# A change to a kernel

A Trainium2 kernel in raw Bass. Each change is traced through the code before it is run; then its result is given, and at the end why.

## The reference

~~~python
import numpy as np
import jax
import jax.numpy as jnp
def _softmax(x, axis=-1):
    return jax.nn.softmax(x, axis=axis)
def _gelu(x):
    return jax.nn.gelu(x, approximate=True)
def _silu(x):
    return jax.nn.silu(x)
def _sigmoid(x):
    return jax.nn.sigmoid(x)
def _layernorm(x, axis=-1, eps=1e-05):
    m = jnp.mean(x, axis=axis, keepdims=True)
    v = jnp.var(x, axis=axis, keepdims=True)
    return (x - m) / jnp.sqrt(v + eps)
def _scatter_add(tgt, idx, src, axis=0):
    return tgt.at[idx].add(src)
def _segment_sum(src, seg, n):
    return jax.ops.segment_sum(src, seg, n)
kernel_name = 'mk_cond_resid_d1_seqx_r4_7cbe75'
def setup_inputs(seed: int=0):
    np.random.seed(seed)
    _w = jnp.asarray
    def _rec_inputs():
        import jax
        import jax.numpy as jnp
        _rk = jax.random.key(seed)
        x = 7.22e-05 + 1 * jax.random.normal(jax.random.fold_in(_rk, 1), (32, 256, 256), jnp.float32)
        _lenS = 256 - jax.random.randint(jax.random.fold_in(_rk, 7), (32,), 0, max(1, 256 // 4) + 1, jnp.int32)
        _lenS2 = 256 - jax.random.randint(jax.random.fold_in(_rk, 8), (32,), 0, max(1, 256 // 4) + 1, jnp.int32)
        cond_8 = jax.random.uniform(jax.random.fold_in(_rk, 11), (32, 8), jnp.float32, 0.0, 0.999837)
        return (x, cond_8)
    x, cond_8 = _rec_inputs()
    def _L0_cond_setup():
        import jax, jax.numpy as jnp
        import numpy as np
        key = jax.random.key(seed)
        k1, k2, k3, k4, k5 = jax.random.split(key, 5)
        B, N, T, O, G = (32, 64, 256, 256, 8)
        x = jax.random.normal(k1, (B, N, T), dtype=jnp.float32)
        y = jax.random.uniform(k2, (B, G), dtype=jnp.float32)
        weight = jax.random.normal(k3, (G, O, T), dtype=jnp.float32) * (1.0 / np.sqrt(T))
        mask = jax.random.uniform(k4, (O, T), dtype=jnp.float32)
        bias = jax.random.normal(k5, (O,), dtype=jnp.float32)
        return {'x': x, 'y': y, 'weight': weight, 'mask': mask, 'bias': bias}
    _L0_cond_all = _L0_cond_setup()
    _L0_cond_in = {k: v for k, v in _L0_cond_all.items() if k in ('weight', 'mask', 'bias')}
    del _L0_cond_all
    return {'x': x, 'cond_8': cond_8, 'L0_cond_weight': _L0_cond_in['weight'], 'L0_cond_mask': _L0_cond_in['mask'], 'L0_cond_bias': _L0_cond_in['bias']}
def reference(x, cond_8, L0_cond_weight, L0_cond_mask, L0_cond_bias):
    import jax
    import jax.numpy as jnp
    def _L0_cond_ref(x, y, weight, mask, bias):
        import jax, jax.numpy as jnp
        import numpy as np
        masked_w = weight * mask[None, :, :]
        w_bot = jnp.einsum('bg,got->bot', y, masked_w)
        return jnp.einsum('bnt,bot->bno', x, w_bot) + bias
    x = x + _L0_cond_ref(x, cond_8, L0_cond_weight, L0_cond_mask, L0_cond_bias)
    return x
_drawn_inputs = setup_inputs
def setup_inputs(seed=0):
    import zlib
    import numpy as np
    out = dict(_drawn_inputs(seed))
    spreads = {}
    factors = {}
    for name, (base, spread) in spreads.items():
        noise = np.random.default_rng([zlib.crc32(name.encode()), seed]).standard_normal(out[name].shape)
        drawn = base * np.exp(spread * noise) if base else spread * noise
        out[name] = jnp.asarray(drawn.astype(out[name].dtype))
    for name, factor in factors.items():
        out[name] = (out[name] * factor).astype(out[name].dtype)
    return out
~~~

## The kernel

This version passes the check below.

~~~python
from contextlib import ExitStack
import concourse.bass as bass
from concourse import mybir
P = 128
F32 = mybir.dt.float32
F32R = mybir.dt.float32r
BF16 = mybir.dt.bfloat16
ALU = mybir.AluOpType
ACT = mybir.ActivationFunctionType
AX_X = mybir.AxisListType.X
AX_XY = mybir.AxisListType.XY
BANK = 512
TILES = 4
ROWS = P // TILES
XS = 8
OS = 4
TS = 4
WS = 4
QU = 4
WARM = 2
def conditional_residual(nc, x, cond, weight, mask, bias, out):
    B, N, T = x.shape
    G, O, _ = weight.shape
    R = P // G
    RT = R // TILES
    KC = T // P
    J = N // P
    PAIRS = B // 2
    CHUNKS = O // (R * QU)
    UNITS = CHUNKS * KC
    PAIR = 2 * J * T
    RUNS = UNITS * TILES * QU
    SPAN = O // CHUNKS
    assert O == N == T and QU * B * R == 2 * PAIR == 4 * BANK and J * O == BANK
    assert QU * T == PAIR and CHUNKS == OS == TILES == 4 and RUNS * 2 * RT == PAIR == 2 * KC * O
    assert KC == 2 and SPAN * 2 == P and QU * RT * 2 == ROWS and QU * B * RT == BANK
    x_dram = x.rearrange("(i b) (p j) t -> i p b (j t)", b=2, j=J)
    out_dram = out.rearrange("(i b) (p j) o -> i p b (j o)", b=2, j=J)
    weight_dram = weight.rearrange("g (c r q) t -> c r g (q t)", r=R, q=QU)
    mask_dram = mask.rearrange("(c r q) t -> c r (q t)", r=R, q=QU)
    with ExitStack() as ctx:
        def sb(name, shape, dt=F32):
            return ctx.enter_context(nc.sbuf_tensor(name, shape, dt))
        def psum(name, shape):
            return ctx.enter_context(nc.psum_tensor(name, shape, F32))
        def sem(name):
            return ctx.enter_context(nc.semaphore(name))
        w_raw = sb("w_raw", [P, RUNS, B, RT])
        w_hi = sb("w_hi", [P, WS, 2, KC * O], F32R)
        w_lo = sb("w_lo", [P, WS, 2, KC * O], F32R)
        weights = sb("weights", [P, CHUNKS, PAIR])
        y = sb("y", [P, B, RT])
        x_ring = sb("x_ring", [P, XS, PAIR])
        out_ring = sb("out_ring", [P, OS, PAIR])
        xt_hi = sb("xt_hi", [P, TS, KC, 2, J, P], F32R)
        xt_lo = sb("xt_lo", [P, TS, KC, 2, J, P], F32R)
        bias_rows = sb("bias_rows", [P, O])
        bias_wide = sb("bias_wide", [P, 2 * J, O])
        ident = sb("ident", [P, P])
        one_at = sb("one_at", [P, SPAN + P], BF16)
        one_of = sb("one_of", [P, QU, B, RT], BF16)
        firsts = sb("firsts", [P, ROWS])
        cond_rows = sb("cond_rows", [B, G])
        cond_wide = sb("cond_wide", [B, R, G])
        diag = sb("diag", [P, RT])
        slots = psum("slots", [P, 4, PAIR])
        def transposes(i):
            return slots[:, 2 * (i % 2) + 1, :]
        def products(i):
            return slots[:, 2 * (i % 2), :]
        yt_psum = slots[:, 3, 0:B]
        cond_loaded = sem("cond_loaded")
        bias_loaded = sem("bias_loaded")
        bias_widened = sem("bias_widened")
        ident_zeroed = sem("ident_zeroed")
        ident_ready = sem("ident_ready")
        firsts_ready = sem("firsts_ready")
        one_zeroed = sem("one_zeroed")
        one_ready = sem("one_ready")
        cond_widened = sem("cond_widened")
        yt_ready = sem("yt_ready")
        diag_ready = sem("diag_ready")
        y_ready = sem("y_ready")
        first_loaded = [sem(f"first_loaded{h}") for h in range(2)]
        chunk_loaded = [sem(f"chunk_loaded{c}") for c in range(1, CHUNKS)]
        masked_by_dve = sem("masked_by_dve")
        masked_by_pool = sem("masked_by_pool")
        unit_ready = sem("unit_ready")
        raw_by_act = sem("raw_by_act")
        raw_by_dve = sem("raw_by_dve")
        w_hi_ready = sem("w_hi_ready")
        w_lo_first = sem("w_lo_first")
        w_lo_ready = sem("w_lo_ready")
        x_loaded = [sem(f"x_loaded{s}") for s in range(XS)]
        stored = [sem(f"stored{s}") for s in range(OS)]
        transposed = sem("transposed")
        xt_hi_ready = sem("xt_hi_ready")
        xt_lo_ready = sem("xt_lo_ready")
        products_ready = sem("products_ready")
        half_ready = sem("half_ready")
        half_done = sem("half_done")
        evacuated = sem("evacuated")
        block = ctx.enter_context(nc.Block())
        HALF = PAIR // 2
        def raw_slot(u, s):
            flat = w_raw[:].rearrange("p m b r -> p (m b r)")
            return flat[:, (2 * u + s) * PAIR:(2 * u + s + 1) * PAIR]
        def parts(i):
            high, low = (w[:, i % WS].rearrange("p b (m r) -> p m b r", r=RT) for w in (w_hi, w_lo))
            return w_raw[:, :, 2 * i:2 * i + 2, :], high, low
        @block.sync
        def _(sp):
            def load_pair(i):
                sp.dma_start(x_ring[:, i % XS, :].rearrange("p (b f) -> p b f", b=2),
                             x_dram[i]).then_inc(x_loaded[i % XS], 16)
            sp.dma_start(cond_rows[:], cond).then_inc(cond_loaded, 16)
            for h in range(2):
                cols = slice(h * HALF, (h + 1) * HALF)
                sp.dma_start(weights[:, 0, cols], weight_dram[0, :, :, cols]).then_inc(first_loaded[h], 16)
            for c in range(1, CHUNKS):
                sp.dma_start(weights[:, c, :], weight_dram[c]).then_inc(chunk_loaded[c - 1], 16)
            load_pair(0)
            load_pair(1)
            sp.dma_start(bias_rows[:], bias.rearrange("(a o) -> a o", a=1).broadcast_to([P, O])).then_inc(bias_loaded, 16)
            for i in range(2, XS):
                load_pair(i)
            for i in range(XS, PAIRS):
                sp.wait_ge(transposed, i - XS + 1)
                load_pair(i)
            for s in range(OS):
                sp.wait_ge(stored[s], 16 * (PAIRS // OS + (s == OS - 1)))
        @block.gpsimd
        def _(pool):
            nc.gpsimd.memset(ident[:], 0.0).then_inc(ident_zeroed, 1)
            pool.wait_ge(ident_zeroed, 1)
            nc.gpsimd.affine_select(out=ident[:], in_=ident[:], compare_op=ALU.not_equal, fill=1.0, base=0,
                                    pattern=[[-1, P]], channel_multiplier=1).then_inc(ident_ready, 1)
            nc.gpsimd.memset(one_at[:], 0.0).then_inc(one_zeroed, 1)
            pool.wait_ge(ident_ready, 1)
            pool.wait_ge(one_zeroed, 1)
            nc.gpsimd.tensor_copy(
                one_at[:, SPAN:2 * SPAN].rearrange("p (i r q) -> p i r q", i=TILES, q=QU),
                ident[:].rearrange("p (i f) -> p i f", i=TILES)[:, :, 0:QU * RT].rearrange("p i (q r) -> p i r q", r=RT),
            ).then_inc(one_ready, 1)
            pool.wait_ge(firsts_ready, 1)
            nc.gpsimd.tensor_copy(
                one_of[:], firsts[:, 0:QU * RT].rearrange("p (q r) -> p q r", r=RT).unsqueeze(2).broadcast_to([P, QU, B, RT]),
            ).then_inc(one_ready, 1)
            pool.wait_ge(chunk_loaded[1], 32)
            nc.gpsimd.tensor_tensor(weights[:, 2, :], weights[:, 2, :], out_ring[:, 2, :],
                                    ALU.mult).then_inc(masked_by_pool, 1)
            pool.wait_ge(bias_loaded, 16)
            nc.gpsimd.tensor_copy(bias_wide[:], bias_rows[:].unsqueeze(1).broadcast_to([P, 2 * J, O])
                                  ).then_inc(bias_widened, 1)
            for i in range(1, PAIRS):
                pool.wait_ge(w_hi_ready, i + 1)
                raw, high, low = parts(i)
                nc.gpsimd.tensor_tensor(low, raw, high.bitcast(F32), ALU.subtract).then_inc(w_lo_ready, 1)
        @block.tensor
        def _(pe):
            def transpose_pair(i):
                if i < 2:
                    pe.wait_ge(raw_by_dve, UNITS - 1 + i)
                else:
                    pe.wait_ge(xt_lo_ready, i - 1)
                pe.wait_ge(x_loaded[i % XS], 16 * (i // XS + 1))
                src = x_ring[:, i % XS, :].rearrange("p (b j t) -> p b j t", b=2, j=J)
                dst = transposes(i).rearrange("p (k b j n) -> p k b j n", k=KC, b=2, j=J)
                for k in range(KC):
                    for b in range(2):
                        for j in range(J):
                            last = nc.tensor.transpose(dst[:, k, b, j, :], src[:, b, j, k * P:(k + 1) * P], ident[:])
                last.then_inc(transposed, 1)
            def weigh_unit(u):
                c, k = u // KC, u % KC
                whole = slots[:, 2 * (u % 2):2 * (u % 2) + 2, :].rearrange("p s f -> p (s f)")
                diagonal = k == c * KC // CHUNKS
                if u >= 2:
                    pe.wait_ge(raw_by_act, u - 1)
                    pe.wait_ge(raw_by_dve, u - 1)
                if k == 0:
                    if c == 0:
                        pe.wait_ge(masked_by_dve, 2)
                    elif c == 1:
                        pe.wait_ge(masked_by_dve, 3)
                    elif c == 2:
                        pe.wait_ge(masked_by_pool, 1)
                    else:
                        pe.wait_ge(masked_by_dve, 4)
                if diagonal:
                    if u == 0:
                        pe.wait_ge(one_ready, 2)
                    at = SPAN * (1 - c % 2)
                    for i in range(TILES):
                        rows = slice(i * ROWS, (i + 1) * ROWS)
                        nc.tensor.matmul(whole[:, i * BANK:(i + 1) * BANK], one_at[rows, at:at + P],
                                         one_of[rows].rearrange("p q b r -> p (q b r)"), start=True, stop=False)
                for q in range(QU):
                    for i in range(TILES):
                        rows = slice(i * ROWS, (i + 1) * ROWS)
                        at = (i * QU + q) * B * RT
                        last = nc.tensor.matmul(whole[:, at:at + B * RT],
                                                weights[rows, c, q * T + k * P:q * T + (k + 1) * P],
                                                y[rows].rearrange("p b r -> p (b r)"), start=not diagonal,
                                                stop=not diagonal or q == QU - 1)
                        if q == QU - 1 and i % 2 == 1:
                            last.then_inc(unit_ready, 1)
            def multiply_pair(i):
                pe.wait_ge(xt_lo_ready, i + 1)
                if i == 0:
                    pe.wait_ge(w_lo_first, 1)
                else:
                    pe.wait_ge(w_lo_ready, i)
                if i >= 2:
                    pe.wait_ge(evacuated, i - 1)
                for b in range(2):
                    for j in range(J):
                        dst = products(i)[:, (b * J + j) * O:(b * J + j + 1) * O]
                        for k in range(KC):
                            high, low = xt_hi[:, i % TS, k, b, j, :], xt_lo[:, i % TS, k, b, j, :]
                            wh, wl = (w[:, i % WS, b].rearrange("p (c k f) -> p k c f", k=KC, f=SPAN)[:, k]
                                      for w in (w_hi, w_lo))
                            nc.tensor.matmul(dst, high, wh, start=(k == 0), stop=False)
                            nc.tensor.matmul(dst, high, wl, start=False, stop=False)
                            last = nc.tensor.matmul(dst, low, wh, start=False, stop=(k == KC - 1))
                    if b == 0 and i == PAIRS - 1:
                        last.then_inc(half_ready, 1)
                last.then_inc(products_ready, 1)
            pe.wait_ge(ident_ready, 1)
            pe.wait_ge(cond_widened, 1)
            nc.tensor.transpose(yt_psum, cond_wide[:].rearrange("b r g -> b (r g)"),
                                ident[0:B, 0:B]).then_inc(yt_ready, 1)
            for _ in range(WARM):
                nc.tensor.matmul(slots[:, 0, 0:P], ident[:], ident[:], start=True, stop=True)
            pe.wait_ge(y_ready, 1)
            for u in range(UNITS):
                weigh_unit(u)
            transpose_pair(0)
            transpose_pair(1)
            multiply_pair(0)
            transpose_pair(2)
            transpose_pair(3)
            for i in range(1, PAIRS):
                multiply_pair(i)
                if i + 3 < PAIRS:
                    transpose_pair(i + 3)
        @block.scalar
        def _(act):
            for h in range(2):
                cols = slice(h * HALF, (h + 1) * HALF)
                act.dma_start(out_ring[:, 0, cols], mask_dram[0, :, cols].unsqueeze(1).broadcast_to([R, G, HALF])
                              ).then_inc(first_loaded[h], 16)
            for c in range(1, CHUNKS):
                act.dma_start(out_ring[:, c, :], mask_dram[c].unsqueeze(1).broadcast_to([R, G, PAIR])
                              ).then_inc(chunk_loaded[c - 1], 16)
            def high_pair(i):
                act.wait_ge(transposed, i + 1)
                if i >= TS:
                    act.wait_ge(products_ready, i - TS + 1)
                nc.scalar.copy(xt_hi[:, i % TS].rearrange("p k b j n -> p (k b j n)"),
                               transposes(i)).then_inc(xt_hi_ready, 1)
            def high_weights(i):
                if i == 0:
                    act.wait_ge(raw_by_act, UNITS)
                    act.wait_ge(raw_by_dve, UNITS)
                if i >= WS:
                    act.wait_ge(products_ready, i - WS + 1)
                raw, high, _ = parts(i)
                nc.scalar.copy(high, raw).then_inc(w_hi_ready, 1)
            def store_pair(i):
                act.wait_ge(evacuated, i + 1)
                act.dma_start(out_dram[i], out_ring[:, i % OS, :].rearrange("p (b f) -> p b f", b=2)
                              ).then_inc(stored[i % OS], 16)
            for u in range(UNITS):
                act.wait_ge(unit_ready, 2 * u + 1)
                nc.scalar.copy(raw_slot(u, 0), slots[:, 2 * (u % 2), :]).then_inc(raw_by_act, 1)
            high_pair(0)
            high_weights(0)
            high_pair(1)
            high_weights(1)
            high_weights(2)
            for i in range(PAIRS - 1):
                if i == 0:
                    high_pair(2)
                if i + 3 < PAIRS:
                    high_pair(i + 3)
                    high_weights(i + 3)
                store_pair(i)
            for b, (done, count) in enumerate(((half_done, 1), (evacuated, PAIRS))):
                act.wait_ge(done, count)
                act.dma_start(out_dram[PAIRS - 1, :, b, :], out_ring[:, OS - 1, b * J * O:(b + 1) * J * O]
                              ).then_inc(stored[OS - 1], 16)
        @block.vector
        def _(dve):
            dve.wait_ge(cond_loaded, 16)
            nc.vector.tensor_copy(cond_wide[:], cond_rows[:].unsqueeze(1).broadcast_to([B, R, G])).then_inc(cond_widened, 1)
            dve.wait_ge(ident_ready, 1)
            nc.vector.tensor_reduce(diag[:], ident[:].rearrange("p (i r g) -> p r i g", i=TILES, r=RT), axis=AX_XY,
                                    op=ALU.add).then_inc(diag_ready, 1)
            nc.vector.tensor_reduce(firsts[:], ident[:].rearrange("p (i f) -> p f i", i=TILES), axis=AX_X,
                                    op=ALU.add).then_inc(firsts_ready, 1)
            dve.wait_ge(diag_ready, 1)
            dve.wait_ge(yt_ready, 1)
            nc.vector.tensor_tensor(y[:], yt_psum.unsqueeze(2).broadcast_to([P, B, RT]),
                                    diag[:].unsqueeze(1).broadcast_to([P, B, RT]), ALU.mult).then_inc(y_ready, 1)
            for h in range(2):
                dve.wait_ge(first_loaded[h], 32)
                cols = slice(h * HALF, (h + 1) * HALF)
                nc.vector.tensor_tensor(weights[:, 0, cols], weights[:, 0, cols], out_ring[:, 0, cols],
                                        ALU.mult).then_inc(masked_by_dve, 1)
            def mask_chunk(c):
                dve.wait_ge(chunk_loaded[c - 1], 32)
                nc.vector.tensor_tensor(weights[:, c, :], weights[:, c, :], out_ring[:, c, :],
                                        ALU.mult).then_inc(masked_by_dve, 1)
            def low_pair(i):
                dve.wait_ge(xt_hi_ready, i + 1)
                high, low = (xt[:, i % TS].rearrange("p k b j n -> p (k b j n)") for xt in (xt_hi, xt_lo))
                nc.vector.tensor_tensor(low, transposes(i), high.bitcast(F32),
                                        ALU.subtract).then_inc(xt_lo_ready, 1)
            def finish(i, lo, hi, done):
                cols = slice(lo * J * O, hi * J * O)
                if i >= OS:
                    dve.wait_ge(stored[i % OS], 16 * (i // OS))
                result = out_ring[:, i % OS, cols].rearrange("p (a r q) -> p a r q", r=RT, q=QU)
                offset = bias_wide[:].rearrange("p a o -> p (a o)")[:, cols].rearrange("p (a r q) -> p a r q", r=RT, q=QU)
                nc.vector.tensor_tensor(result, products(i)[:, cols].rearrange("p (a q r) -> p a r q", r=RT, q=QU),
                                        offset, ALU.add).then_inc(done, 1)
            for u in range(UNITS):
                if u == 1:
                    mask_chunk(1)
                if u == 4:
                    mask_chunk(3)
                dve.wait_ge(unit_ready, 2 * u + 2)
                nc.vector.tensor_copy(raw_slot(u, 1), slots[:, 2 * (u % 2) + 1, :]).then_inc(raw_by_dve, 1)
            low_pair(0)
            dve.wait_ge(w_hi_ready, 1)
            raw, high, low = parts(0)
            nc.vector.tensor_tensor(low, raw, high.bitcast(F32), ALU.subtract).then_inc(w_lo_first, 1)
            low_pair(1)
            dve.wait_ge(bias_widened, 1)
            dve.wait_ge(masked_by_pool, 1)
            for i in range(PAIRS - 1):
                dve.wait_ge(products_ready, i + 1)
                finish(i, 0, 2, evacuated)
                if i == 0:
                    low_pair(2)
                if i + 3 < PAIRS:
                    low_pair(i + 3)
            dve.wait_ge(half_ready, 1)
            finish(PAIRS - 1, 0, 1, half_done)
            dve.wait_ge(products_ready, PAIRS)
            finish(PAIRS - 1, 1, 2, evacuated)
_INS = ["x", "cond_8", "L0_cond_weight", "L0_cond_mask", "L0_cond_bias"]
def kernel(**inputs):
    import numpy as np
    import concourse.bacc as bacc
    from concourse.bass_utils import run_bass_kernel_spmd
    nc = bacc.Bacc("TRN2", target_bir_lowering=False, num_devices=1)
    arrays, args = {}, []
    for name in _INS:
        a = np.ascontiguousarray(inputs[name])
        arrays[f"in_{name}"] = a
        args.append(nc.dram_tensor(f"in_{name}", a.shape, mybir.dt.from_np(a.dtype), kind="ExternalInput").ap())
    shape = inputs["x"].shape
    out = nc.dram_tensor("out", shape, F32, kind="ExternalOutput").ap()
    conditional_residual(nc, *args, out)
    result = run_bass_kernel_spmd(nc, [arrays], core_ids=[0])
    return result.results[0]["out"]
~~~

## The check

Each version is built for the chip and then run in the instruction-level simulator with its race detector on. The run must end, and the outputs must be finite and agree with the reference within bounds. A version can fail by a data race, a semaphore race, a deadlock, NaN or inf, wrong values, a read of memory that it has not written, or a refusal by the build. The simulator fills memory that was never written with NaN and refuses most reads of bytes that still belong to an earlier tile.

## Change 1, to the kernel above

~~~diff
--- before.py
+++ after.py
@@ -8,36 +8,35 @@
 ALU = mybir.AluOpType
 ACT = mybir.ActivationFunctionType
 AX_X = mybir.AxisListType.X
-AX_XY = mybir.AxisListType.XY
+B, N, T, O, G = 32, 256, 256, 256, 8
 BANK = 512
 TILES = 4
 ROWS = P // TILES
+RT = ROWS // G
+R = TILES * RT
+QU = 4
+KC = T // P
+HO = O // P
+SPAN = R * QU
+CHUNKS = O // SPAN
+UNITS = CHUNKS * KC
+PAIRS = B // 2
+PAIR = 2 * N * KC
+HALF = PAIR // 2
+BY_SPREAD = 2
 XS = 8
 OS = 4
 TS = 4
 WS = 4
-QU = 4
-WARM = 2
-def conditional_residual(nc, x, cond, weight, mask, bias, out):
-    B, N, T = x.shape
-    G, O, _ = weight.shape
-    R = P // G
-    RT = R // TILES
-    KC = T // P
-    J = N // P
-    PAIRS = B // 2
-    CHUNKS = O // (R * QU)
-    UNITS = CHUNKS * KC
-    PAIR = 2 * J * T
-    RUNS = UNITS * TILES * QU
-    SPAN = O // CHUNKS
-    assert O == N == T and QU * B * R == 2 * PAIR == 4 * BANK and J * O == BANK
-    assert QU * T == PAIR and CHUNKS == OS == TILES == 4 and RUNS * 2 * RT == PAIR == 2 * KC * O
-    assert KC == 2 and SPAN * 2 == P and QU * RT * 2 == ROWS and QU * B * RT == BANK
-    x_dram = x.rearrange("(i b) (p j) t -> i p b (j t)", b=2, j=J)
-    out_dram = out.rearrange("(i b) (p j) o -> i p b (j o)", b=2, j=J)
-    weight_dram = weight.rearrange("g (c r q) t -> c r g (q t)", r=R, q=QU)
-    mask_dram = mask.rearrange("(c r q) t -> c r (q t)", r=R, q=QU)
+SLOTS = 4
+WARM = 8
+AT_SPREAD = T
+AT_Y = AT_SPREAD + BY_SPREAD * P
+AT_BIAS = AT_Y + B * RT
+FRONT = AT_BIAS + HO
+def conditional_residual(nc, x, front, weight, mask, out):
+    assert QU * T == PAIR and O == N == T and QU * B * RT == BANK and R * BY_SPREAD == ROWS
+    assert SPAN * 2 == P and QU * RT * 2 == ROWS and KC == HO == BY_SPREAD == 2 and TILES == QU
     with ExitStack() as ctx:
         def sb(name, shape, dt=F32):
             return ctx.enter_context(nc.sbuf_tensor(name, shape, dt))
@@ -45,88 +44,84 @@
             return ctx.enter_context(nc.psum_tensor(name, shape, F32))
         def sem(name):
             return ctx.enter_context(nc.semaphore(name))
-        w_raw = sb("w_raw", [P, RUNS, B, RT])
+        w_raw = sb("w_raw", [P, KC * O, B])
         w_hi = sb("w_hi", [P, WS, 2, KC * O], F32R)
         w_lo = sb("w_lo", [P, WS, 2, KC * O], F32R)
         weights = sb("weights", [P, CHUNKS, PAIR])
-        y = sb("y", [P, B, RT])
+        first = sb("first", [P, FRONT])
         x_ring = sb("x_ring", [P, XS, PAIR])
+        x_hi = sb("x_hi", [P, TS, PAIR], F32R)
+        x_lo = sb("x_lo", [P, TS, PAIR], F32R)
         out_ring = sb("out_ring", [P, OS, PAIR])
-        xt_hi = sb("xt_hi", [P, TS, KC, 2, J, P], F32R)
-        xt_lo = sb("xt_lo", [P, TS, KC, 2, J, P], F32R)
-        bias_rows = sb("bias_rows", [P, O])
-        bias_wide = sb("bias_wide", [P, 2 * J, O])
+        zeros = sb("zeros", [P, P])
         ident = sb("ident", [P, P])
         one_at = sb("one_at", [P, SPAN + P], BF16)
-        one_of = sb("one_of", [P, QU, B, RT], BF16)
+        one_of = sb("one_of", [P, QU * RT, B], BF16)
         firsts = sb("firsts", [P, ROWS])
-        cond_rows = sb("cond_rows", [B, G])
-        cond_wide = sb("cond_wide", [B, R, G])
-        diag = sb("diag", [P, RT])
-        slots = psum("slots", [P, 4, PAIR])
-        def transposes(i):
-            return slots[:, 2 * (i % 2) + 1, :]
-        def products(i):
-            return slots[:, 2 * (i % 2), :]
-        yt_psum = slots[:, 3, 0:B]
-        cond_loaded = sem("cond_loaded")
-        bias_loaded = sem("bias_loaded")
-        bias_widened = sem("bias_widened")
+        slots = psum("slots", [P, SLOTS, PAIR])
+        y = first[:, AT_Y:AT_Y + B * RT]
+        def bias(h):
+            return first[:, AT_BIAS + h:AT_BIAS + h + 1]
+        front_loaded = sem("front_loaded")
+        zeroed = sem("zeroed")
         ident_zeroed = sem("ident_zeroed")
         ident_ready = sem("ident_ready")
         firsts_ready = sem("firsts_ready")
         one_zeroed = sem("one_zeroed")
         one_ready = sem("one_ready")
-        cond_widened = sem("cond_widened")
-        yt_ready = sem("yt_ready")
-        diag_ready = sem("diag_ready")
-        y_ready = sem("y_ready")
         first_loaded = [sem(f"first_loaded{h}") for h in range(2)]
         chunk_loaded = [sem(f"chunk_loaded{c}") for c in range(1, CHUNKS)]
+        mask_spread = sem("mask_spread")
         masked_by_dve = sem("masked_by_dve")
         masked_by_pool = sem("masked_by_pool")
         unit_ready = sem("unit_ready")
         raw_by_act = sem("raw_by_act")
         raw_by_dve = sem("raw_by_dve")
-        w_hi_ready = sem("w_hi_ready")
-        w_lo_first = sem("w_lo_first")
-        w_lo_ready = sem("w_lo_ready")
         x_loaded = [sem(f"x_loaded{s}") for s in range(XS)]
         stored = [sem(f"stored{s}") for s in range(OS)]
-        transposed = sem("transposed")
-        xt_hi_ready = sem("xt_hi_ready")
-        xt_lo_ready = sem("xt_lo_ready")
+        x_hi_first = sem("x_hi_first")
+        x_lo_first = sem("x_lo_first")
+        x_hi_ready = sem("x_hi_ready")
+        x_lo_ready = sem("x_lo_ready")
+        w_hi_ready = sem("w_hi_ready")
+        w_lo_ready = sem("w_lo_ready")
         products_ready = sem("products_ready")
-        half_ready = sem("half_ready")
-        half_done = sem("half_done")
-        evacuated = sem("evacuated")
+        evacuated = [sem(f"evacuated{h}") for h in range(HO)]
         block = ctx.enter_context(nc.Block())
-        HALF = PAIR // 2
         def raw_slot(u, s):
-            flat = w_raw[:].rearrange("p m b r -> p (m b r)")
-            return flat[:, (2 * u + s) * PAIR:(2 * u + s + 1) * PAIR]
-        def parts(i):
-            high, low = (w[:, i % WS].rearrange("p b (m r) -> p m b r", r=RT) for w in (w_hi, w_lo))
-            return w_raw[:, :, 2 * i:2 * i + 2, :], high, low
+            at = 2 * ((u % KC) * CHUNKS + u // KC) + s
+            return w_raw[:].rearrange("p m b -> p (m b)")[:, at * PAIR:(at + 1) * PAIR]
+        def raw_pair(i):
+            return w_raw[:, :, 2 * i:2 * i + 2].rearrange("p m b -> p b m")
         @block.sync
         def _(sp):
             def load_pair(i):
-                sp.dma_start(x_ring[:, i % XS, :].rearrange("p (b f) -> p b f", b=2),
-                             x_dram[i]).then_inc(x_loaded[i % XS], 16)
-            sp.dma_start(cond_rows[:], cond).then_inc(cond_loaded, 16)
-            for h in range(2):
-                cols = slice(h * HALF, (h + 1) * HALF)
-                sp.dma_start(weights[:, 0, cols], weight_dram[0, :, :, cols]).then_inc(first_loaded[h], 16)
+                sp.dma_start(x_ring[:, i % XS, :], x[i]).then_inc(x_loaded[i % XS], 16)
+            def store_half(i, h):
+                sp.wait_ge(evacuated[h], i + 1)
+                sp.dma_start(out[i, :, h * HALF:(h + 1) * HALF], out_ring[:, i % OS, h * HALF:(h + 1) * HALF]
+                             ).then_inc(stored[i % OS], 16)
+            sp.dma_start(first[:], front).then_inc(front_loaded, 16)
             for c in range(1, CHUNKS):
-                sp.dma_start(weights[:, c, :], weight_dram[c]).then_inc(chunk_loaded[c - 1], 16)
-            load_pair(0)
-            load_pair(1)
-            sp.dma_start(bias_rows[:], bias.rearrange("(a o) -> a o", a=1).broadcast_to([P, O])).then_inc(bias_loaded, 16)
-            for i in range(2, XS):
+                sp.dma_start(weights[:, c, :], weight[c]).then_inc(chunk_loaded[c - 1], 16)
+                if c >= BY_SPREAD:
+                    sp.dma_start(out_ring[:, c, :], mask[c - BY_SPREAD]).then_inc(chunk_loaded[c - 1], 16)
+            for i in range(XS):
                 load_pair(i)
-            for i in range(XS, PAIRS):
-                sp.wait_ge(transposed, i - XS + 1)
-                load_pair(i)
+            for i in range(PAIRS - 1):
+                if i + XS < PAIRS:
+                    if i == 0:
+                        sp.wait_ge(products_ready, HO)
+                    elif i == 1:
+                        sp.wait_ge(x_lo_first, 1)
+                    else:
+                        sp.wait_ge(x_lo_ready, i - 1)
+                    load_pair(i + XS)
+                sp.wait_ge(evacuated[0], i + 1)
+                sp.wait_ge(evacuated[1], i + 1)
+                sp.dma_start(out[i], out_ring[:, i % OS, :]).then_inc(stored[i % OS], 16)
+            store_half(PAIRS - 1, 0)
+            store_half(PAIRS - 1, 1)
             for s in range(OS):
                 sp.wait_ge(stored[s], 16 * (PAIRS // OS + (s == OS - 1)))
         @block.gpsimd
@@ -139,38 +134,34 @@
             pool.wait_ge(ident_ready, 1)
             pool.wait_ge(one_zeroed, 1)
             nc.gpsimd.tensor_copy(
-                one_at[:, SPAN:2 * SPAN].rearrange("p (i r q) -> p i r q", i=TILES, q=QU),
-                ident[:].rearrange("p (i f) -> p i f", i=TILES)[:, :, 0:QU * RT].rearrange("p i (q r) -> p i r q", r=RT),
+                one_at[:, SPAN:2 * SPAN].rearrange("p (i f) -> p i f", i=TILES),
+                ident[:].rearrange("p (i f) -> p i f", i=TILES)[:, :, 0:QU * RT],
             ).then_inc(one_ready, 1)
             pool.wait_ge(firsts_ready, 1)
             nc.gpsimd.tensor_copy(
-                one_of[:], firsts[:, 0:QU * RT].rearrange("p (q r) -> p q r", r=RT).unsqueeze(2).broadcast_to([P, QU, B, RT]),
+                one_of[:], firsts[:, 0:QU * RT].unsqueeze(2).broadcast_to([P, QU * RT, B]),
             ).then_inc(one_ready, 1)
-            pool.wait_ge(chunk_loaded[1], 32)
-            nc.gpsimd.tensor_tensor(weights[:, 2, :], weights[:, 2, :], out_ring[:, 2, :],
-                                    ALU.mult).then_inc(masked_by_pool, 1)
-            pool.wait_ge(bias_loaded, 16)
-            nc.gpsimd.tensor_copy(bias_wide[:], bias_rows[:].unsqueeze(1).broadcast_to([P, 2 * J, O])
-                                  ).then_inc(bias_widened, 1)
-            for i in range(1, PAIRS):
-                pool.wait_ge(w_hi_ready, i + 1)
-                raw, high, low = parts(i)
-                nc.gpsimd.tensor_tensor(low, raw, high.bitcast(F32), ALU.subtract).then_inc(w_lo_ready, 1)
+            for c in range(BY_SPREAD, CHUNKS):
+                pool.wait_ge(chunk_loaded[c - 1], 32)
+                nc.gpsimd.tensor_tensor(weights[:, c, :], weights[:, c, :], out_ring[:, c, :],
+                                        ALU.mult).then_inc(masked_by_pool, 1)
+            pool.wait_ge(x_loaded[1], 16)
+            nc.gpsimd.tensor_copy(x_hi[:, 1, :], x_ring[:, 1, :]).then_inc(x_hi_first, 1)
+            pool.wait_ge(x_hi_first, 1)
+            nc.gpsimd.tensor_tensor(x_lo[:, 1, :], x_ring[:, 1, :], x_hi[:, 1, :].bitcast(F32),
+                                    ALU.subtract).then_inc(x_lo_first, 1)
         @block.tensor
         def _(pe):
-            def transpose_pair(i):
-                if i < 2:
-                    pe.wait_ge(raw_by_dve, UNITS - 1 + i)
-                else:
-                    pe.wait_ge(xt_lo_ready, i - 1)
-                pe.wait_ge(x_loaded[i % XS], 16 * (i // XS + 1))
-                src = x_ring[:, i % XS, :].rearrange("p (b j t) -> p b j t", b=2, j=J)
-                dst = transposes(i).rearrange("p (k b j n) -> p k b j n", k=KC, b=2, j=J)
-                for k in range(KC):
-                    for b in range(2):
-                        for j in range(J):
-                            last = nc.tensor.transpose(dst[:, k, b, j, :], src[:, b, j, k * P:(k + 1) * P], ident[:])
-                last.then_inc(transposed, 1)
+            def spread_masks():
+                pe.wait_ge(front_loaded, 16)
+                for n in range(BY_SPREAD):
+                    for i in range(TILES):
+                        c = (i + n) % BY_SPREAD
+                        rows = slice(i * ROWS, (i + 1) * ROWS)
+                        last = nc.tensor.matmul(slots[:, 2 + c, i * T:(i + 1) * T],
+                                                first[rows, AT_SPREAD + c * P:AT_SPREAD + (c + 1) * P],
+                                                first[rows, 0:T], start=True, stop=True)
+                last.then_inc(mask_spread, 1)
             def weigh_unit(u):
                 c, k = u // KC, u % KC
                 whole = slots[:, 2 * (u % 2):2 * (u % 2) + 2, :].rearrange("p s f -> p (s f)")
@@ -178,191 +169,176 @@
                 if u >= 2:
                     pe.wait_ge(raw_by_act, u - 1)
                     pe.wait_ge(raw_by_dve, u - 1)
-                if k == 0:
-                    if c == 0:
-                        pe.wait_ge(masked_by_dve, 2)
-                    elif c == 1:
-                        pe.wait_ge(masked_by_dve, 3)
-                    elif c == 2:
-                        pe.wait_ge(masked_by_pool, 1)
-                    else:
-                        pe.wait_ge(masked_by_dve, 4)
+                if u == 1 or u == 2:
+                    pe.wait_ge(masked_by_dve, 3)
+                if c >= BY_SPREAD and k == 0:
+                    pe.wait_ge(masked_by_pool, c - BY_SPREAD + 1)
+                for q in range(QU):
+                    if u == 0 and q % 2 == 0:
+                        pe.wait_ge(masked_by_dve, q // 2 + 1)
+                    for i in range(TILES):
+                        rows = slice(i * ROWS, (i + 1) * ROWS)
+                        at = (i * QU + q) * B * RT
+                        last = nc.tensor.matmul(whole[:, at:at + B * RT],
+                                                weights[rows, c, q * T + k * P:q * T + (k + 1) * P],
+                                                y[rows], start=True, stop=not diagonal)
+                        if not diagonal and q == QU - 1 and i % 2 == 1:
+                            last.then_inc(unit_ready, 1)
                 if diagonal:
                     if u == 0:
                         pe.wait_ge(one_ready, 2)
                     at = SPAN * (1 - c % 2)
                     for i in range(TILES):
                         rows = slice(i * ROWS, (i + 1) * ROWS)
-                        nc.tensor.matmul(whole[:, i * BANK:(i + 1) * BANK], one_at[rows, at:at + P],
-                                         one_of[rows].rearrange("p q b r -> p (q b r)"), start=True, stop=False)
-                for q in range(QU):
-                    for i in range(TILES):
-                        rows = slice(i * ROWS, (i + 1) * ROWS)
-                        at = (i * QU + q) * B * RT
-                        last = nc.tensor.matmul(whole[:, at:at + B * RT],
-                                                weights[rows, c, q * T + k * P:q * T + (k + 1) * P],
-                                                y[rows].rearrange("p b r -> p (b r)"), start=not diagonal,
-                                                stop=not diagonal or q == QU - 1)
-                        if q == QU - 1 and i % 2 == 1:
+                        last = nc.tensor.matmul(whole[:, i * BANK:(i + 1) * BANK], one_at[rows, at:at + P],
+                                                one_of[rows].rearrange("p m b -> p (m b)"), start=False, stop=True)
+                        if i % 2 == 1:
                             last.then_inc(unit_ready, 1)
             def multiply_pair(i):
-                pe.wait_ge(xt_lo_ready, i + 1)
-                if i == 0:
-                    pe.wait_ge(w_lo_first, 1)
+                if i >= SLOTS:
+                    pe.wait_ge(evacuated[0], i - SLOTS + 1)
+                    pe.wait_ge(evacuated[1], i - SLOTS + 1)
+                if i == 1:
+                    pe.wait_ge(x_lo_first, 1)
                 else:
-                    pe.wait_ge(w_lo_ready, i)
-                if i >= 2:
-                    pe.wait_ge(evacuated, i - 1)
-                for b in range(2):
-                    for j in range(J):
-                        dst = products(i)[:, (b * J + j) * O:(b * J + j + 1) * O]
+                    pe.wait_ge(x_lo_ready, i - 1)
+                pe.wait_ge(w_lo_ready, i)
+                for h in range(HO):
+                    for b in range(2):
+                        dst = slots[:, i % SLOTS, h * HALF + b * N:h * HALF + (b + 1) * N]
                         for k in range(KC):
-                            high, low = xt_hi[:, i % TS, k, b, j, :], xt_lo[:, i % TS, k, b, j, :]
-                            wh, wl = (w[:, i % WS, b].rearrange("p (c k f) -> p k c f", k=KC, f=SPAN)[:, k]
-                                      for w in (w_hi, w_lo))
-                            nc.tensor.matmul(dst, high, wh, start=(k == 0), stop=False)
-                            nc.tensor.matmul(dst, high, wl, start=False, stop=False)
-                            last = nc.tensor.matmul(dst, low, wh, start=False, stop=(k == KC - 1))
-                    if b == 0 and i == PAIRS - 1:
-                        last.then_inc(half_ready, 1)
-                last.then_inc(products_ready, 1)
-            pe.wait_ge(ident_ready, 1)
-            pe.wait_ge(cond_widened, 1)
-            nc.tensor.transpose(yt_psum, cond_wide[:].rearrange("b r g -> b (r g)"),
-                                ident[0:B, 0:B]).then_inc(yt_ready, 1)
+                            wh, wl = (w[:, i % WS, b, k * O + h * P:k * O + (h + 1) * P] for w in (w_hi, w_lo))
+                            xh, xl = (v[:, i % TS, (k * 2 + b) * N:(k * 2 + b + 1) * N] for v in (x_hi, x_lo))
+                            nc.tensor.matmul(dst, wh, xh, start=(k == 0), stop=False)
+                            nc.tensor.matmul(dst, wh, xl, start=False, stop=False)
+                            last = nc.tensor.matmul(dst, wl, xh, start=False, stop=(k == KC - 1))
+                    last.then_inc(products_ready, 1)
+            pe.wait_ge(zeroed, 1)
             for _ in range(WARM):
-                nc.tensor.matmul(slots[:, 0, 0:P], ident[:], ident[:], start=True, stop=True)
-            pe.wait_ge(y_ready, 1)
+                nc.tensor.matmul(slots[:, 0, 0:P], zeros[:], zeros[:], start=True, stop=True)
+            spread_masks()
             for u in range(UNITS):
                 weigh_unit(u)
-            transpose_pair(0)
-            transpose_pair(1)
-            multiply_pair(0)
-            transpose_pair(2)
-            transpose_pair(3)
+            pe.wait_ge(raw_by_act, UNITS)
+            pe.wait_ge(raw_by_dve, UNITS)
+            pe.wait_ge(x_loaded[0], 16)
+            for h in range(HO):
+                for b in range(2):
+                    for k in range(KC):
+                        last = nc.tensor.matmul(slots[:, 0, h * HALF + b * N:h * HALF + (b + 1) * N],
+                                                w_raw[:, k * O + h * P:k * O + (h + 1) * P, b],
+                                                x_ring[:, 0, (k * 2 + b) * N:(k * 2 + b + 1) * N],
+                                                start=(k == 0), stop=(k == KC - 1))
+                last.then_inc(products_ready, 1)
             for i in range(1, PAIRS):
                 multiply_pair(i)
-                if i + 3 < PAIRS:
-                    transpose_pair(i + 3)
         @block.scalar
         def _(act):
             for h in range(2):
                 cols = slice(h * HALF, (h + 1) * HALF)
-                act.dma_start(out_ring[:, 0, cols], mask_dram[0, :, cols].unsqueeze(1).broadcast_to([R, G, HALF])
-                              ).then_inc(first_loaded[h], 16)
-            for c in range(1, CHUNKS):
-                act.dma_start(out_ring[:, c, :], mask_dram[c].unsqueeze(1).broadcast_to([R, G, PAIR])
-                              ).then_inc(chunk_loaded[c - 1], 16)
-            def high_pair(i):
-                act.wait_ge(transposed, i + 1)
+                act.dma_start(weights[:, 0, cols], weight[0, :, cols]).then_inc(first_loaded[h], 16)
+            def high_x(i):
+                act.wait_ge(x_loaded[i % XS], 16 * (i // XS + 1))
                 if i >= TS:
-                    act.wait_ge(products_ready, i - TS + 1)
-                nc.scalar.copy(xt_hi[:, i % TS].rearrange("p k b j n -> p (k b j n)"),
-                               transposes(i)).then_inc(xt_hi_ready, 1)
+                    act.wait_ge(products_ready, HO * (i - TS + 1))
+                nc.scalar.copy(x_hi[:, i % TS, :], x_ring[:, i % XS, :]).then_inc(x_hi_ready, 1)
             def high_weights(i):
-                if i == 0:
+                if i == 1:
                     act.wait_ge(raw_by_act, UNITS)
                     act.wait_ge(raw_by_dve, UNITS)
                 if i >= WS:
-                    act.wait_ge(products_ready, i - WS + 1)
-                raw, high, _ = parts(i)
-                nc.scalar.copy(high, raw).then_inc(w_hi_ready, 1)
-            def store_pair(i):
-                act.wait_ge(evacuated, i + 1)
-                act.dma_start(out_dram[i], out_ring[:, i % OS, :].rearrange("p (b f) -> p b f", b=2)
-                              ).then_inc(stored[i % OS], 16)
+                    act.wait_ge(products_ready, HO * (i - WS + 1))
+                nc.scalar.copy(w_hi[:, i % WS], raw_pair(i)).then_inc(w_hi_ready, 1)
+            def finish(i):
+                act.wait_ge(products_ready, HO * i + 1)
+                if i >= OS:
+                    act.wait_ge(stored[i % OS], 16 * (i // OS))
+                nc.scalar.activation(out_ring[:, i % OS, 0:HALF], slots[:, i % SLOTS, 0:HALF], ACT.Identity,
+                                     bias=bias(0)).then_inc(evacuated[0], 1)
             for u in range(UNITS):
                 act.wait_ge(unit_ready, 2 * u + 1)
                 nc.scalar.copy(raw_slot(u, 0), slots[:, 2 * (u % 2), :]).then_inc(raw_by_act, 1)
-            high_pair(0)
-            high_weights(0)
-            high_pair(1)
             high_weights(1)
+            high_x(2)
             high_weights(2)
-            for i in range(PAIRS - 1):
-                if i == 0:
-                    high_pair(2)
+            act.wait_ge(front_loaded, 16)
+            for i in range(PAIRS):
+                finish(i)
                 if i + 3 < PAIRS:
-                    high_pair(i + 3)
+                    high_x(i + 3)
                     high_weights(i + 3)
-                store_pair(i)
-            for b, (done, count) in enumerate(((half_done, 1), (evacuated, PAIRS))):
-                act.wait_ge(done, count)
-                act.dma_start(out_dram[PAIRS - 1, :, b, :], out_ring[:, OS - 1, b * J * O:(b + 1) * J * O]
-                              ).then_inc(stored[OS - 1], 16)
         @block.vector
         def _(dve):
-            dve.wait_ge(cond_loaded, 16)
-            nc.vector.tensor_copy(cond_wide[:], cond_rows[:].unsqueeze(1).broadcast_to([B, R, G])).then_inc(cond_widened, 1)
+            nc.vector.memset(zeros[:], 0.0).then_inc(zeroed, 1)
             dve.wait_ge(ident_ready, 1)
-            nc.vector.tensor_reduce(diag[:], ident[:].rearrange("p (i r g) -> p r i g", i=TILES, r=RT), axis=AX_XY,
-                                    op=ALU.add).then_inc(diag_ready, 1)
             nc.vector.tensor_reduce(firsts[:], ident[:].rearrange("p (i f) -> p f i", i=TILES), axis=AX_X,
                                     op=ALU.add).then_inc(firsts_ready, 1)
-            dve.wait_ge(diag_ready, 1)
-            dve.wait_ge(yt_ready, 1)
-            nc.vector.tensor_tensor(y[:], yt_psum.unsqueeze(2).broadcast_to([P, B, RT]),
-                                    diag[:].unsqueeze(1).broadcast_to([P, B, RT]), ALU.mult).then_inc(y_ready, 1)
+            dve.wait_ge(mask_spread, 1)
             for h in range(2):
-                dve.wait_ge(first_loaded[h], 32)
+                dve.wait_ge(first_loaded[h], 16)
                 cols = slice(h * HALF, (h + 1) * HALF)
-                nc.vector.tensor_tensor(weights[:, 0, cols], weights[:, 0, cols], out_ring[:, 0, cols],
+                nc.vector.tensor_tensor(weights[:, 0, cols], weights[:, 0, cols], slots[:, 2, cols],
                                         ALU.mult).then_inc(masked_by_dve, 1)
-            def mask_chunk(c):
-                dve.wait_ge(chunk_loaded[c - 1], 32)
-                nc.vector.tensor_tensor(weights[:, c, :], weights[:, c, :], out_ring[:, c, :],
-                                        ALU.mult).then_inc(masked_by_dve, 1)
-            def low_pair(i):
-                dve.wait_ge(xt_hi_ready, i + 1)
-                high, low = (xt[:, i % TS].rearrange("p k b j n -> p (k b j n)") for xt in (xt_hi, xt_lo))
-                nc.vector.tensor_tensor(low, transposes(i), high.bitcast(F32),
-                                        ALU.subtract).then_inc(xt_lo_ready, 1)
-            def finish(i, lo, hi, done):
-                cols = slice(lo * J * O, hi * J * O)
+            dve.wait_ge(chunk_loaded[0], 16)
+            nc.vector.tensor_tensor(weights[:, 1, :], weights[:, 1, :], slots[:, 3, :],
+                                    ALU.mult).then_inc(masked_by_dve, 1)
+            def low_x(i):
+                dve.wait_ge(x_hi_ready, i - 1)
+                nc.vector.tensor_tensor(x_lo[:, i % TS, :], x_ring[:, i % XS, :], x_hi[:, i % TS, :].bitcast(F32),
+                                        ALU.subtract).then_inc(x_lo_ready, 1)
+            def low_weights(i):
+                dve.wait_ge(w_hi_ready, i)
+                nc.vector.tensor_tensor(w_lo[:, i % WS], raw_pair(i), w_hi[:, i % WS].bitcast(F32),
+                                        ALU.subtract).then_inc(w_lo_ready, 1)
+            def finish(i):
+                dve.wait_ge(products_ready, HO * (i + 1))
                 if i >= OS:
                     dve.wait_ge(stored[i % OS], 16 * (i // OS))
-                result = out_ring[:, i % OS, cols].rearrange("p (a r q) -> p a r q", r=RT, q=QU)
-                offset = bias_wide[:].rearrange("p a o -> p (a o)")[:, cols].rearrange("p (a r q) -> p a r q", r=RT, q=QU)
-                nc.vector.tensor_tensor(result, products(i)[:, cols].rearrange("p (a q r) -> p a r q", r=RT, q=QU),
-                                        offset, ALU.add).then_inc(done, 1)
+                nc.vector.tensor_scalar(out_ring[:, i % OS, HALF:PAIR], slots[:, i % SLOTS, HALF:PAIR], bias(1), None,
+                                        ALU.add).then_inc(evacuated[1], 1)
             for u in range(UNITS):
-                if u == 1:
-                    mask_chunk(1)
-                if u == 4:
-                    mask_chunk(3)
                 dve.wait_ge(unit_ready, 2 * u + 2)
                 nc.vector.tensor_copy(raw_slot(u, 1), slots[:, 2 * (u % 2) + 1, :]).then_inc(raw_by_dve, 1)
-            low_pair(0)
-            dve.wait_ge(w_hi_ready, 1)
-            raw, high, low = parts(0)
-            nc.vector.tensor_tensor(low, raw, high.bitcast(F32), ALU.subtract).then_inc(w_lo_first, 1)
-            low_pair(1)
-            dve.wait_ge(bias_widened, 1)
-            dve.wait_ge(masked_by_pool, 1)
-            for i in range(PAIRS - 1):
-                dve.wait_ge(products_ready, i + 1)
-                finish(i, 0, 2, evacuated)
-                if i == 0:
-                    low_pair(2)
+            low_weights(1)
+            low_x(2)
+            low_weights(2)
+            dve.wait_ge(front_loaded, 16)
+            for i in range(PAIRS):
+                finish(i)
                 if i + 3 < PAIRS:
-                    low_pair(i + 3)
-            dve.wait_ge(half_ready, 1)
-            finish(PAIRS - 1, 0, 1, half_done)
-            dve.wait_ge(products_ready, PAIRS)
-            finish(PAIRS - 1, 1, 2, evacuated)
-_INS = ["x", "cond_8", "L0_cond_weight", "L0_cond_mask", "L0_cond_bias"]
+                    low_x(i + 3)
+                    low_weights(i + 3)
 def kernel(**inputs):
     import numpy as np
     import concourse.bacc as bacc
     from concourse.bass_utils import run_bass_kernel_spmd
+    x, cond, weight, mask, bias = (np.asarray(inputs[name]) for name in (
+        "x", "cond_8", "L0_cond_weight", "L0_cond_mask", "L0_cond_bias"))
+    x_in = x.reshape(PAIRS, 2, N, KC, P).transpose(0, 4, 3, 1, 2).reshape(PAIRS, P, PAIR)
+    weight_in = weight.reshape(G, CHUNKS, TILES, QU, RT, T).transpose(1, 2, 4, 0, 3, 5).reshape(CHUNKS, P, PAIR)
+    rows = mask.reshape(CHUNKS, TILES, QU, RT, T)
+    mask_in = np.broadcast_to(rows[BY_SPREAD:].transpose(0, 1, 3, 2, 4)[:, :, :, None],
+                              (CHUNKS - BY_SPREAD, TILES, RT, G, QU, T)).reshape(CHUNKS - BY_SPREAD, P, PAIR)
+    front = np.zeros((P, FRONT), np.float32)
+    front[:, 0:T] = rows[:BY_SPREAD].transpose(2, 0, 1, 3, 4).reshape(P, T)
+    spread = front[:, AT_SPREAD:AT_Y].reshape(TILES, BY_SPREAD, R, BY_SPREAD, R, G)
+    for c in range(BY_SPREAD):
+        for r in range(R):
+            spread[:, c, r, c, r, :] = 1.0
+    front[:, AT_SPREAD:AT_Y] = spread.reshape(P, BY_SPREAD * P)
+    y = np.zeros((TILES, RT, G, RT, B), np.float32)
+    for r in range(RT):
+        y[:, r, :, r, :] = cond.T
+    front[:, AT_Y:AT_BIAS] = y.reshape(P, B * RT)
+    front[:, AT_BIAS:FRONT] = bias.reshape(HO, P).T
     nc = bacc.Bacc("TRN2", target_bir_lowering=False, num_devices=1)
     arrays, args = {}, []
-    for name in _INS:
-        a = np.ascontiguousarray(inputs[name])
+    for name, a in (("x", x_in), ("front", front), ("weight", weight_in), ("mask", mask_in)):
+        a = np.ascontiguousarray(a)
         arrays[f"in_{name}"] = a
         args.append(nc.dram_tensor(f"in_{name}", a.shape, mybir.dt.from_np(a.dtype), kind="ExternalInput").ap())
-    shape = inputs["x"].shape
-    out = nc.dram_tensor("out", shape, F32, kind="ExternalOutput").ap()
+    out = nc.dram_tensor("out", (PAIRS, P, PAIR), F32, kind="ExternalOutput").ap()
     conditional_residual(nc, *args, out)
     result = run_bass_kernel_spmd(nc, [arrays], core_ids=[0])
-    return result.results[0]["out"]
+    got = np.asarray(result.results[0]["out"]).reshape(PAIRS, P, HO, 2, N)
+    return np.ascontiguousarray(got.transpose(0, 3, 4, 2, 1).reshape(B, N, O))
~~~

### Trace

1. Hunks in order.
- Constants: RT=4, R=16, SPAN=64, CHUNKS=4, UNITS=8, PAIRS=16, PAIR=1024, HALF=512, WARM=8, FRONT=642.
- Buffers: `w_raw` becomes [P,512,32]; new `first`, `x_hi`, `x_lo`, `zeros`; semaphores `front_loaded`, `mask_spread`, `x_hi_first`, `x_lo_first`, `evacuated[2]`.
- Sync: loads `first`, chunks 1-3, masks 2-3, x, and now issues the stores.
- Pool: new `one_at`/`one_of` layout, masks chunks 2-3, splits pair 1 of x.
- PE: `spread_masks` into slots 2, 3; `weigh_unit` moves the identity matmul after the weight matmuls and changes `start`; pair 0 in plain fp32; four product slots.
- ACT, DVE: `high_x`, `low_x`, split `finish`.
- Host: rearranged inputs and output.

2. Warm-up and `spread_masks`. `zeros` is written by the DVE memset, and PE waits `zeroed`. Slot s covers banks 2s and 2s+1. The output `slots[:, 2 + c, i*256:(i+1)*256]` with c=(i+n)%2 gives, for n=0: i=0 bank 4, i=1 bank 6, i=2 bank 5, i=3 bank 7. For n=1: i=0 bank 6, i=1 bank 4, i=2 bank 7, i=3 bank 5.
Each bank is therefore written by two row tiles: bank 6 by tile 1 and then tile 0, three matmuls apart, with no semaphore between. The Trainium skill, "PSUM — Partial Sum Buffer", says different row tiles may not access one bank at the same time and software must synchronise them. Matmuls start and complete in program order, but tiles overlap in flight. In n=1, tile 0's matmul follows its own n=0 matmul on the same rows; nothing printed makes it wait for tile 1's n=0 write to finish. This is a possible bank conflict that depends on timing.
On values: each matmul is a single group with `start=True`, and nothing accumulates, so cleared bits do no harm.

3. Spread values. Partition p of `front[:, 0:T]` is (q, c', tile, r), so row tile i holds q=i. The spread matrix has ones at (c'=c, r')→column (r', g). Output partition (tile, r, g), column q*T+t, then holds mask[c, tile, q, r, t]. `weight_in` has partition (tile, r, g) and columns (q, t), which matches. The `front[:, AT_SPREAD:AT_Y].reshape(...)` result is assigned back, so copy or view makes no difference.

4. Slot 2/3 reuse. DVE waits `mask_spread` 1 and reads slot 2 (counts 1, 2) and slot 3 (count 3). Unit 1 writes slots 2, 3 behind `pe.wait_ge(masked_by_dve, 3)`. Unit 0 writes slots 0, 1; q=0 waits count 1 (columns 0:512, covering q=0,1) and q=2 waits count 2. Chunk 1 at u=2 is covered by count 3. Chunks 2 and 3 wait `masked_by_pool` 1 and 2. `chunk_loaded[0]` has one DMA, waited at 16; indices 1 and 2 have two DMAs each, waited at 32. The counts agree.

5. The flags in `weigh_unit`. `diagonal = k == c*2//4` holds for u=0 (c=0,k=0), u=2 (c=1,k=0), u=5 (c=2,k=1) and u=7 (c=3,k=1).
The weight matmuls write `at = (i*4+q)*128`. Tile i owns bank i of `whole`, and q selects columns q*128 to (q+1)*128 of it. Every one now carries `start=True`, with M=128, so all four quadrants are written.
Does the identity matmul still add onto all four pieces? The same skill page states that `first_mm` clears the written-bits of the whole 2 KiB bank on the quadrants written, and that a matmul without it overwrites where the bit is clear.
Bank 0, u=0:
- q=0 clears, sets columns 0-127.
- q=1 clears, sets 128-255.
- q=2 clears, sets 256-383.
- q=3 clears, sets 384-511.
Only columns 384-511 remain set. The data of q=0..2 is still there, with its bits clear.

6. The identity matmul, `whole[:, i*BANK:(i+1)*BANK]` with `start=False, stop=True`, spans all 512 columns. It adds on columns 384-511 and overwrites columns 0-383 with the identity pattern, zeros and ones. In the passing code the identity matmul came first with `start=True` and set all 512 bits, and the weight matmuls used `start=not diagonal`, which is False there. That ordering is what the change removes.
In four of the eight units, three quarters of the conditioned weights are lost. For every output o with q≠3, the half of the contraction (128 values of t) containing the diagonal has its weights replaced by the identity alone.
Size: a weight entry is a sum of 8 terms y·w·mask, with standard deviation about sqrt(8·(1/3)·(1/256)·(1/3)) ≈ 0.059. Over 128 values of t the missing term is about 0.059·11.3 ≈ 0.67, against outputs of order 1.7. By the written-bits rule the values are finite and this error does not depend on the schedule.
Also, q=0..2 in diagonal units are opened with `stop=False` and closed only by the wider matmul. The skill page says the last flag has no hardware effect. Whether the builder checks open groups is not shown in the printed lines.

7. Raw layout. `raw_slot` places a unit at (k*4+c)*2048 floats; inside it the order is (i, q, r, b), so m = k*256 + c*64 + i*16 + q*4 + r = k*O + o. All 16 slots are written. `unit_ready` gets two increments per unit on both paths, at i=1 and i=3, for 16 in total. The stationary operand `w_raw[:, ..., b]` is fp32 with a 32-element column step over 128 columns, inside the row.

8. Pair pipeline.
- `x_hi_ready` counts from pair 2, so `low_x(i)` waits i-1 and `multiply_pair(i)` waits `x_lo_ready` i-1.
- `w_hi_ready` and `w_lo_ready` count from pair 1, and both are waited at i.
- `high_x(5)` waits `products_ready` 4, the end of pair 1, before overwriting slot 1. `high_x(15)` waits 24.
- Pair 0 writes slot 0 after both raw counts reach 8.
- `load_pair(8)` waits `products_ready` 2, `load_pair(9)` waits `x_lo_first`, and `load_pair(15)` waits `x_lo_ready` 6, which is pair 7.
- ACT `finish` reads bank 2s after count 2i+1, while PE writes bank 2s+1, a different bank.
- `multiply_pair(4)` waits both `evacuated` at 1.
No cycle appears: `high_x(i+3)` needs only pair i-1 done and a load issued earlier.

9. `out_ring` slots 2 and 3 hold masks. Pool's reads precede `masked_by_pool`, which PE waits at u=4 and u=6, before any `products_ready`, which `finish(2)` and `finish(3)` wait. `stored[s]` reaches 64 for s=0..2; slot 3 gets three full stores and two halves, 80, matching the final waits. Pool's `tensor_copy` into float32r `x_hi` is a new operand; the Trainium skill does not say whether that engine may write the type.

10. SBUF per partition: `w_raw` 64 KiB, `w_hi`/`w_lo` 32, `weights` 16, `x_ring` 32, `x_hi`/`x_lo` 32, `out_ring` 16, the rest under 6. The total is about 198 KiB against about 208.

11. Weighing. By the written-bits rule the overwrite of steps 5-6 does not depend on the schedule and gives large finite errors. The row-tile bank sharing of step 2 comes earlier but is only possible, and its alternating order puts three other matmuls between the two writes of a bank. The float32r write on Pool and the open groups rest on behaviour that is not shown. The forecast is wrong values.

Verdict before the run: it gives wrong values (chance of passing: 5 in 100).

### Result

The version failed with a data race.

~~~text
PsumBankConflict: PSUM bank conflict (core 0): PE WRITE(slots) and the earlier PE WRITE(slots) both use PSUM bank 6, partitions 0-31, and nothing orders them: the earlier instruction is PE instruction #10 and engine PE is only synchronized with PE instructions through #0. PSUM collision: two Tensor Engine matmuls from different row tiles (stationary operands at SBUF partitions 32 and 0, tiling mode 32x128) write the same PSUM bank quadrant (partitions 0-127 and 0-127) without ordering. The PE array runs different row tiles of one tiling mode concurrently; on trn2 this is NRT error 1004 (PSUM_COLLISION) at 4 or more fp32 columns per matmul and silently wrong sums at 1-2 columns.
Prior Instruction I-169 :  PE Matmult out=[dt.float32@slots_set+3328:[[4096, 128], [1, 256]]] in=[dt.float32@first_set+20544:[[642, 32], [1, 256]], dt.float32@first_set+20928:[[642, 32], [1, 128]]] start_tensor_calc=True stop_tensor_calc=True tile_size=(32, 128) tile_position=(32, 0) 
Current Instruction I-172 :  PE Matmult out=[dt.float32@slots_set+3072:[[4096, 128], [1, 256]]] in=[dt.float32@first_set:[[642, 32], [1, 256]], dt.float32@first_set+384:[[642, 32], [1, 128]]] start_tensor_calc=True stop_tensor_calc=True tile_size=(32, 128) tile_position=(0, 0) 
~~~

## Trying a fix

Step 2 found it: instruction #10 (row tile 32) and I-172 (row tile 0) both write bank 6 in `spread_masks`, one per round of `n`, unordered. Round 1 needs a wait on round 0's completion. Steps 5-6's bit-clearing `start=True` in `weigh_unit` also needs mending.

~~~diff
--- before.py
+++ after.py
@@ -156,4 +156,6 @@
                 pe.wait_ge(front_loaded, 16)
                 for n in range(BY_SPREAD):
+                    if n > 0:
+                        pe.wait_ge(mask_spread, n)
                     for i in range(TILES):
                         c = (i + n) % BY_SPREAD
@@ -162,5 +164,5 @@
                                                 first[rows, AT_SPREAD + c * P:AT_SPREAD + (c + 1) * P],
                                                 first[rows, 0:T], start=True, stop=True)
-                last.then_inc(mask_spread, 1)
+                    last.then_inc(mask_spread, 1)
             def weigh_unit(u):
                 c, k = u // KC, u % KC
@@ -182,5 +184,5 @@
                         last = nc.tensor.matmul(whole[:, at:at + B * RT],
                                                 weights[rows, c, q * T + k * P:q * T + (k + 1) * P],
-                                                y[rows], start=True, stop=not diagonal)
+                                                y[rows], start=q == 0 or not diagonal, stop=not diagonal)
                         if not diagonal and q == QU - 1 and i % 2 == 1:
                             last.then_inc(unit_ready, 1)
@@ -274,5 +276,5 @@
             nc.vector.tensor_reduce(firsts[:], ident[:].rearrange("p (i f) -> p f i", i=TILES), axis=AX_X,
                                     op=ALU.add).then_inc(firsts_ready, 1)
-            dve.wait_ge(mask_spread, 1)
+            dve.wait_ge(mask_spread, BY_SPREAD)
             for h in range(2):
                 dve.wait_ge(first_loaded[h], 16)
~~~

Within a round each row tile has its own bank; the new wait orders round 1 after round 0, and DVE waits for both counts. In diagonal units only `q == 0` clears bits, so later pieces overwrite clear columns and the identity matmul adds on all 512. The main risk is a check that objects to `start=False` on columns whose group was opened by a narrower matmul. The other counts and layouts agree on recounting. Chance of passing: 85 in 100.

The patched version passed the check.

The run confirms both mends together: the wait on `mask_spread` between rounds cures the bank conflict, and `start=q == 0 or not diagonal` leaves the identity matmul adding. Neither hunk was tested alone, and the patched version was not run on a chip. The wait gives up any overlap between the two rounds; giving tile i its own bank in `spread_masks`, as `whole` does in `weigh_unit`, would need no wait between the rounds, but the DVE's reads of slots 2 and 3 would have to follow the new layout.

## Why change 1 failed

The Trainium skill, "PSUM — Partial Sum Buffer", requires software to order writes by different row tiles into one bank and quadrant. Before the change the masks came by DMA, and tile i kept to bank i of `whole`.

On a chip an overlap at 256 columns raises error 1004 by that page; whether this pair would overlap there was not run.

For the second fault the same page's rule decides: `first_mm` clears the written-bits of the whole bank on the quadrants written. Before the change the identity matmul came first, and `start=not diagonal` kept the later ones from clearing.

The trace in hindsight. Step 2 found the pair, "bank 6 by tile 1 and then tile 0", with correct bank numbers, but called it "a possible bank conflict that depends on timing", and step 11 ranked it as "only possible". The assumption was that a conflict is met only if the writes overlap on the schedule run. The check asks whether anything orders them, and step 2 had already found no semaphore between. `spread_masks()` runs before every `weigh_unit(u)`, so the conflict comes ahead of any comparison of values.

Step 11 also miscounts: "three other matmuls between the two writes of a bank". For banks 6 and 7 there are two, for banks 4 and 5 four, and spacing orders nothing.

Steps 9 and 11 also treat a float32r write on Pool as something the printed lines leave open. The kernel before the change shows such a write and passes: its Pool loop writes `low`, a view of the F32R tensor `w_lo`.

Steps 5-6 agree with the skill page on the written-bits. No run shows their wrong values: the first stopped at the conflict, and the patched version mends both at once.

To carry over. Such an unordered pair counts as met where it is issued, ahead of a later value error, and a few matmuls of spacing do not order it.
